# A change to a kernel

A Trainium2 kernel in raw Bass. Each change is traced through the code before it is run; then its result is given, and at the end why.

## The inputs

The reference program's inputs, by name, type and shape:

~~~text
L0_attn_x: float32 [8, 512, 128]
L0_attn_wq: float32 [128, 128]
L0_attn_bq: float32 [128]
L0_attn_wk: float32 [128, 128]
L0_attn_bk: float32 [128]
L0_attn_wv: float32 [128, 128]
L0_attn_bv: float32 [128]
L0_attn_wc: float32 [128, 128]
L0_attn_bc: float32 [128]
L0_ffn_router_w: float32 [8, 128]
L0_ffn_router_b: float32 [8]
L0_ffn_experts_inter: float32 [7, 128, 512]
L0_ffn_experts_out: float32 [7, 512, 128]
L1_attn_Wq: float32 [128, 128]
L1_attn_bq: float32 [128]
L1_attn_Wk: float32 [128, 128]
L1_attn_bk: float32 [128]
L1_attn_Wv: float32 [128, 128]
L1_attn_bv: float32 [128]
L1_attn_Wo: float32 [128, 128]
L1_attn_bo: float32 [128]
L1_ffn_signatures_raw: float32 [64, 128]
L1_ffn_knot_values: float32 [8]
L1_ffn_temperature: float32 [1]
L1_ffn_compress_w1: float32 [128, 32]
L1_ffn_compress_b1: float32 [32]
L1_ffn_compress_w2: float32 [32, 2]
L1_ffn_compress_b2: float32 [2]
L1_ffn_spline_w1: float32 [64, 2, 16]
L1_ffn_spline_b1: float32 [64, 16]
L1_ffn_spline_w2: float32 [64, 16, 1]
L1_ffn_spline_b2: float32 [64, 1]
L1_ffn_directions: float32 [64, 128]
L1_ffn_norm_gamma: float32 [128]
L1_ffn_norm_beta: float32 [128]
L1_ffn_output_scale: float32 [1]
L2_attn_Wq: float32 [128, 1024]
L2_attn_Wk: float32 [128, 1024]
L2_attn_Wv: float32 [128, 1024]
L2_attn_Wo: float32 [1024, 128]
L2_attn_bo: float32 [128]
L2_ffn_W: float32 [32, 128, 128]
L2_ffn_b: float32 [32, 128]
L2_ffn_ids: int32 [8]
L2_ffn_weights: float32 [8]
L3_attn_Wq: float32 [128, 128]
L3_attn_bq: float32 [128]
L3_attn_Wk: float32 [128, 128]
L3_attn_bk: float32 [128]
L3_attn_Wv: float32 [128, 128]
L3_attn_bv: float32 [128]
L3_ffn_gate_w: float32 [8, 128]
L3_ffn_w_up: float32 [8, 128, 512]
L3_ffn_w_down: float32 [8, 512, 128]
~~~

## The kernel

This version passes the check below. Parts that the changes do not touch are left out, as marked.

~~~python
from collections import namedtuple
from contextlib import ExitStack
import numpy as np
import concourse.bass as bass
import concourse.mybir as mybir
F32 = mybir.dt.float32
BF16 = mybir.dt.bfloat16
I32 = mybir.dt.int32
ALU = mybir.AluOpType
ACT = mybir.ActivationFunctionType
AX = mybir.AxisListType
P = 128
D = 128
B, L = 8, 512
TB = L // P
NT = B * TB
BT = 4
NB = 4
WT = NB * TB
EPS = 1e-5
KINDS = 8
class Chain:
    def __init__(self, eng, sem):
        self.eng, self.sem, self.n = eng, sem, 0
    def __call__(self, ins):
        ins.then_inc(self.sem, 1)
        self.n += 1
        self.eng.wait_ge(self.sem, self.n)
    def free(self, ins):
        ins.then_inc(self.sem, 1)
        self.n += 1
# ... lines 32 to 34 left out
ALL_SEMS = Shared()
def semaphores(nc, names):
    for n in names.split():
        if n not in ALL_SEMS.made:
            ALL_SEMS.made[n] = ALL_SEMS.ctx.enter_context(nc.semaphore(n))
    return namedtuple("Semaphores", names)(*[ALL_SEMS.made[n] for n in names.split()])
def clear(nc, s):
    cleared = range(min(h.num for h in s), max(h.num for h in s) + 1)
    assert set(cleared) <= {h.num for h in ALL_SEMS.made.values()}
    nc.all_engine_barrier(sems_to_clear=cleared)
NORM_SEMS = "v_chain g_chain a_chain p_chain var_ready rstd_ready xn_ready xnT_psum xnT_ready "
class Norm:
    def __init__(self, nc, ctx, G, s, tag, psum=None, n=1):
        sb = lambda name, shape, dt=F32: ctx.enter_context(nc.sbuf_tensor(f"{tag}_{name}", shape, dt))
        self.nc, self.G, self.s = nc, G, s
# ... lines 50 to 57 left out
        self.psum = [psum] if psum is not None else [
            ctx.enter_context(nc.psum_tensor(f"{tag}_psT{i}", [P, L], F32))[:] for i in range(min(n, 2))]
# ... lines 60 to 77 left out
    def scale(self, dve, turn, src=None, dst=None):
        src, dst = (self.xb, self.xn) if src is None else (src, dst)
        dve.wait_ge(self.s.rstd_ready, turn)
        for t in range(self.tiles):
            dve.tensor_scalar(dst[:, t, :], src[:, t, :], self.mv[:, t, 0:1], self.rstd[:, t:t + 1],
                              ALU.subtract, ALU.mult).then_inc(self.s.xn_ready, 1)
    def gpsimd(self, pool, turn=1):
        pool.wait_ge(self.s.var_ready, turn)
# ... lines 86 to 96 left out
        for k in range(self.n):
            act.wait_ge(self.s.xnT_psum, k + 1)
            act.activation(self.xnT[:, k * L:(k + 1) * L], self.psum[k % len(self.psum)], ACT.Copy).then_inc(self.s.xnT_ready, 1)
def setup(nc, ctx, inp):
    sb = lambda n, shape, dt=F32: ctx.enter_context(nc.sbuf_tensor(n, shape, dt))
# ... lines 102 to 117 stand in the diff
                pool.memset(G.x[:, NT:, :], 0.0).then_inc(s.cleared, 1)
                pool.memset(G.ident[:], 0.0).then_inc(s.cleared, 1)
                pool.wait_ge(s.cleared, 3)
                pool.affine_select(out=G.ident[:], in_=G.ident[:], compare_op=ALU.not_equal, fill=1.0,
                                   base=0, pattern=[[-1, P]], channel_multiplier=1).then_inc(s.made, 1)
# ... lines 123 to 129 stand in the diff
        s = semaphores(nc, "stored")
        with nc.Block() as block:
            @block.sync
            def _(sp):
                for q in range(4):
                    sp.dma_start(out.rearrange("b (t p) d -> p (b t) d", p=P)[
# ... lines 136 to 183 stand in the diff
        N = Norm(nc, ctx, G, s, tag, n=NB)
        y = [ctx.enter_context(nc.psum_tensor(f"{tag}_ps_y{i}", [P, TB, D], F32)) for i in range(2)]
        t1 = ctx.enter_context(nc.sbuf_tensor(tag + "_t", [P, WT, D], F32))
        with nc.Fori(0, B // NB) as b:
            with nc.Block() as block:
# ... lines 189 to 201 left out
                def _(pool):
                    N.gpsimd(pool)
                @block.scalar
                def _(act):
                    N.scalar(act)
# ... lines 207 to 218 left out
def row_layout(w):
    return w.partition_broadcast(P)
def top2_mask(do, dve, T, probs, mask, n):
# ... lines 222 to 226 left out
    do(dve.tensor_tensor(T.gt, pj, pe_, ALU.is_gt))
    do(dve.tensor_tensor(T.gt, T.gt, T.eq, ALU.add))
    do(dve.tensor_reduce(mask, T.gt, AX.X, ALU.add))
    do(dve.tensor_scalar(mask, mask, 2.0, None, ALU.is_lt))
def softmax_rows(do, dve, act_signal, probs, logits, m, n):
# ... lines 232 to 284 stand in the diff
    with ExitStack() as ctx:
        sb = lambda n, shape, dt=F32: ctx.enter_context(nc.sbuf_tensor(f"{tag}_{n}", shape, dt))
        s = semaphores(nc, NORM_SEMS + "logits_psum shifted exp_ready y_ready y_used")
        ps_l = ctx.enter_context(nc.psum_tensor(tag + "_ps_l", [P, 512], F32))
        psT = ctx.enter_context(nc.psum_tensor(tag + "_psT", [P, L], F32))
# ... lines 290 to 293 left out
        acc = sb("acc", [P, WT, D])
        T = RankTiles(eq=sb("eq", [P, WT, E, E])[:], gt=sb("gt", [P, WT, E, E])[:], before=G.before[:])
        with nc.Fori(0, B // NB) as b:
# ... lines 297 to 337 left out
                def _(pool):
                    N.gpsimd(pool)
                @block.scalar
                def _(act):
                    N.scalar(act)
                    act.wait_ge(s.shifted, 1)
                    act.activation(probs[:], probs[:], ACT.Exp).then_inc(s.exp_ready, 1)
# ... lines 345 to 358 left out
                                             G.M[:, 4 * h:4 * h + 4, :], start=True, stop=True)
                        last.then_inc(s.y_ready, 1)
            clear(nc, s)
def capacity_experts_prepare(nc, ctx, G, inp):
    sb = lambda n, shape, dt=F32: ctx.enter_context(nc.sbuf_tensor(n, shape, dt))
# ... lines 364 to 387 stand in the diff
    C = I // P
    CAP = -(-B * L // KINDS)
    with ExitStack() as ctx:
        sb = lambda n, shape, dt=F32: ctx.enter_context(nc.sbuf_tensor(f"{tag}_{n}", shape, dt))
        xnT_all = sb("xnT_all", [D, B * L])
# ... lines 393 to 396 left out
        with ExitStack() as own:
            s = semaphores(nc, NORM_SEMS + "logits_psum shifted exp_ready")
            N = Norm(nc, own, G, s, tag, n=NB)
            so = lambda n, shape, dt=F32: own.enter_context(nc.sbuf_tensor(f"{tag}_{n}", shape, dt))
# ... lines 401 to 403 left out
            T = RankTiles(eq=so("eq", [P, WT, KINDS, KINDS])[:], gt=so("gt", [P, WT, KINDS, KINDS])[:],
                          before=G.before[:])
# ... lines 406 to 435 left out
                    def _(pool):
                        N.gpsimd(pool)
                    @block.scalar
                    def _(act):
                        N.scalar(act)
                        act.wait_ge(s.xnT_ready, NB)
                        act.activation(xnT_all[:, bass.ds(b * (NB * L), NB * L)], N.xnT[:], ACT.Copy).then_inc(s.a_chain, 1)
                        act.wait_ge(s.shifted, 1)
                        act.activation(probs[:], probs[:], ACT.Exp).then_inc(s.exp_ready, 1)
                    @block.tensor
                    def _(pe):
                        N.tensor(pe)
                        pe.wait_ge(s.xnT_ready, NB)
                        for t in range(WT):
                            last = pe.matmul(ps_l[:, t * KINDS:(t + 1) * KINDS], N.xnT[:, t * P:(t + 1) * P],
                                             G.routerT[:], start=True, stop=True)
                        last.then_inc(s.logits_psum, 1)
                clear(nc, s)
        with ExitStack() as own:
            so = lambda n, shape, dt=F32: own.enter_context(nc.sbuf_tensor(f"{tag}_{n}", shape, dt))
# ... lines 456 to 464 left out
                def _(sp):
                    sp.dma_start(Wi[:], inp["L0_ffn_experts_inter"].rearrange("e d i -> d e i")
                                 ).then_inc(s.experts_loaded, 16)
                    sp.dma_start(Wo[:], inp["L0_ffn_experts_out"].rearrange("e (c p) d -> p e c d", p=P)
                                 ).then_inc(s.experts_loaded, 16)
                    sp.wait_ge(s.experts_loaded, 32)
                    sp.wait_ge(s.rows_ready, 8)
                    sp.dma_start(rows_dram, rows[:]).then_inc(s.rows_stored, 16)
                    sp.wait_ge(s.rows_stored, 16)
# ... lines 474 to 513 left out
        with ExitStack() as own:
            so = lambda n, shape, dt=F32: own.enter_context(nc.sbuf_tensor(f"{tag}_{n}", shape, dt))
            s = semaphores(nc, "weights_here up_psum hidden_ready hidden_used sumT_ready "
                                    "out_psum v_chain x_here")
            up = own.enter_context(nc.psum_tensor(tag + "_ps_up", [P, C, 512], F32))
# ... lines 519 to 524 left out
            with nc.Fori(0, n_batches) as b:
                with nc.Block() as block:
                    @block.sync
                    def _(sp):
                        for e in range(E):
                            sp.dma_start(weight[:, e, :], rows_dram[e, bass.ds(b * L, L)].partition_broadcast(P)
                                         ).then_inc(s.weights_here, 16)
                        sp.wait_ge(s.weights_here, 16 * E)
                    @block.scalar
                    def _(act):
                        act.activation(xm[:], xnT_all[:, bass.ds(b * L, L)], ACT.Copy).then_inc(s.x_here, 1)
                        act.wait_ge(s.hidden_used, E * C)
                        act.activation(sumT[:], sumT_ps[:], ACT.Copy).then_inc(s.sumT_ready, 1)
                    @block.tensor
                    def _(pe):
                        def hidden_of(e, c):
                            if e >= 1:
                                pe.wait_ge(s.hidden_ready, (e - 1) * C + c + 1)
# ... lines 543 to 547 left out
                        for e in range(E):
                            for c in range(C):
                                if e + 1 < E:
                                    hidden_of(e + 1, c)
                                pe.wait_ge(s.hidden_ready, e * C + c + 1)
# ... lines 553 to 560 left out
                    def _(dve):
                        do = Chain(dve, s.v_chain)
                        for e in range(E):
                            dve.wait_ge(s.weights_here, 16 * E)
                            for c in range(C):
                                dve.wait_ge(s.up_psum, e * C + c + 1)
                                if e >= 2:
                                    dve.wait_ge(s.hidden_used, (e - 2) * C + c + 1)
# ... lines 569 to 573 left out
                        do(dve.tensor_tensor(G.x[:, bass.ds(b * TB, TB), :], out_ps[:], xb[:], ALU.add))
                clear(nc, s)
def segment_attention_prepare(nc, ctx, G, inp):
    sb = lambda n, shape, dt=F32: ctx.enter_context(nc.sbuf_tensor(n, shape, dt))
    G.seg_w = {n: sb(f"seg_{n}", [D, D]) for n in ("wq", "wk", "wv", "wc")}
# ... lines 579 to 601 stand in the diff
    ST = P // SEG
    SCALE = float(np.float32(1.0) / np.sqrt(np.float32(8)))
    with ExitStack() as ctx:
        sb = lambda n, shape, dt=F32: ctx.enter_context(nc.sbuf_tensor(f"{tag}_{n}", shape, dt))
        pb = lambda n, shape: ctx.enter_context(nc.psum_tensor(f"{tag}_ps_{n}", shape, F32))
        s = semaphores(nc, NORM_SEMS + "q_psum k_psum v_psum qk_ready v_ready s_psum sg_psum shifted exp_ready "
# ... lines 608 to 617 left out
        with nc.Fori(0, B) as b:
            with nc.Block() as block:
                @block.vector
                def _(dve):
# ... lines 622 to 627 left out
                    dve.tensor_tensor(v[:], v_ps[:].rearrange("p (t d) -> p t d", d=D),
                                      G.seg_bv[:].unsqueeze(1).to_broadcast([P, TB, D]), ALU.add).then_inc(s.v_ready, 1)
                    dve.tensor_tensor(vg[:], g_ps[0:NS, 0:D], G.seg_bv[0:NS, :], ALU.add).then_inc(s.v_ready, 1)
# ... lines 631 to 642 left out
                    dve.tensor_scalar(sg[:], sg[:], mg[:, 0:1], None, ALU.subtract).then_inc(s.shifted, 1)
# ... lines 644 to 648 left out
                    for i in range(ST):
                        rows = slice(i * SEG, (i + 1) * SEG)
                        dve.tensor_copy(G.seg_P[rows, :, rows], pT[rows]).then_inc(s.p_ready, 1)
# ... lines 652 to 667 left out
                def _(pool):
                    N.gpsimd(pool)
                @block.scalar
                def _(act):
                    N.scalar(act)
                    act.wait_ge(s.q_psum, 1)
                    act.activation(qT[:], q_ps[:], ACT.Identity, bias=G.seg_bq[:, 0:1]).then_inc(s.qk_ready, 1)
                    act.wait_ge(s.k_psum, 1)
                    act.activation(kT[:], k_ps[:], ACT.Identity, bias=G.seg_bk[:, 0:1]).then_inc(s.qk_ready, 1)
# ... lines 677 to 681 left out
                def _(pe):
# ... lines 683 to 705 left out
                    pe.transpose(g_ps[0:NS, 256:256 + NS], sg[:], G.ident[0:NS, 0:NS]).then_inc(s.pgT_psum, 1)
# ... lines 707 to 712 left out
                    last.then_inc(s.out_psum, 1)
            clear(nc, s)
GRID = 16
COMP_H = 32
# ... lines 717 to 780 stand in the diff
        sb = lambda n, shape, dt=F32: ctx.enter_context(nc.sbuf_tensor(f"{tag}_{n}", shape, dt))
        xn_all, route = sb("xn_all", [P, NT, D]), sb("route", [P, NT, NR])
        cl, lo, comp = sb("cl", [P, NT, KINDS]), sb("lo", [P, NT, KINDS]), sb("comp", [P, NT, 2])
        chosen = sb("chosen", [P, NT, KINDS, KINDS])
        with ExitStack() as own:
            s = semaphores(nc, NORM_SEMS + "route_psum")
# ... lines 787 to 792 left out
                    def _(dve):
                        do = Chain(dve, s.v_chain)
                        N.vector(dve, do, b)
                        dve.wait_ge(s.xn_ready, WT)
                        do(dve.tensor_copy(xn_all[:, tiles, :], N.xn[:]))
                    @block.gpsimd
                    def _(pool):
                        N.gpsimd(pool)
                    @block.scalar
                    def _(act):
                        N.scalar(act)
                        for k in range(NB):
                            act.wait_ge(s.route_psum, k + 1)
                            act.activation(route[:, bass.ds(b * WT + k * TB, TB), :], r_ps[k % 2][:, :, 0:NR], ACT.Copy
                                           ).then_inc(s.a_chain, 1)
# ... lines 808 to 820 left out
        with ExitStack() as own:
            so = lambda n, shape, dt=F32: own.enter_context(nc.sbuf_tensor(f"{tag}_{n}", shape, dt))
            s = semaphores(nc, "v_chain to_exp exp_ready pre_gelu gelu_ready pre_tanh tanh_ready")
# ... lines 824 to 892 left out
        with ExitStack() as own:
            so = lambda n, shape, dt=F32: own.enter_context(nc.sbuf_tensor(f"{tag}_{n}", shape, dt))
# ... lines 895 to 905 left out
                    def _(act):
                        act.activation(ch[:], chosen[:, tiles].rearrange("p t c j -> p t (c j)"), ACT.Copy
                                       ).then_inc(s.chosen_here, 1)
                        for k in range(NB):
                            act.wait_ge(s.chosenT_psum, k + 1)
                            act.activation(chT[:, k], chT_ps[k % 2][:], ACT.Copy).then_inc(s.chosenT_ready, 1)
                            act.wait_ge(s.rows_psum, k + 1)
                            act.activation(rows[:, k * TB:(k + 1) * TB], row_ps[k % 2][:, :, 0:T_ALL], ACT.Copy
                                           ).then_inc(s.rows_ready, 1)
# ... lines 915 to 931 left out
                    def _(pool):
                        N.gpsimd(pool)
# ... lines 934 to 964 left out
H, W8 = 16, 8
LANE = 64
SHIFT = 6 * W8
PRODUCTS = (("h", "h"), ("h", "m"), ("m", "h"), ("h", "l"), ("l", "h"), ("m", "m"))
def narrow_prepare(nc, ctx, G, inp, k):
    sb = lambda n, shape, dt=F32: ctx.enter_context(nc.sbuf_tensor(f"n{k}_{n}", shape, dt))
    R = f"L{k}_attn_"
    G.nw = sb("w", [D, 3 * D])
    G.nb = sb("b", [P, 3 * D])
    loads = [(G.nw[:, i * D:(i + 1) * D], inp[R + n + ("" if k == 1 else "T")]) for i, n in enumerate(("Wq", "Wk", "Wv"))]
    loads += [(G.nb[:, i * D:(i + 1) * D], row_layout(inp[R + n])) for i, n in enumerate(("bq", "bk", "bv"))]
    if k == 1:
        G.nwo, G.nbo = sb("wo", [D, D]), sb("bo", [P, D])
        G.rope = sb("rope", [P, 2, TB, W8 // 2])
        loads += [(G.nwo[:], inp[R + "Wo"]), (G.nbo[:], row_layout(inp[R + "bo"])), (G.rope[:], inp["rope"])]
    G.lanes = [sb(f"lanes{i}", [P, TB, 2 * H, LANE], BF16) for i in range(2)]
    G.v_pad = [sb(f"v_pad{i}", [P, TB, H, 32]) for i in range(2)]
    with ExitStack() as own:
        s = semaphores(nc, "nw_loaded lanes_cleared lanes_set")
        with nc.Block() as block:
            @block.sync
            def _(sp):
                for to, of in loads:
                    sp.dma_start(to, of).then_inc(s.nw_loaded, 16)
                sp.wait_ge(s.nw_loaded, 16 * len(loads))
# ... lines 990 to 1001 stand in the diff
    QH = 4
    LAG = 2
    PLAG = 2
    HEADS = BT * H
# ... lines 1006 to 1012 left out
    with ExitStack() as ctx:
        sb = lambda n, shape, dt=F32: ctx.enter_context(nc.sbuf_tensor(f"{tag}_{n}", shape, dt))
        pb = lambda n, shape, dt=F32: ctx.enter_context(nc.psum_tensor(f"{tag}_ps_{n}", shape, dt))
        s = semaphores(nc, "v_chain p_chain var_ready rstd_ready xn_ready xnT_psum xnT_ready "
# ... lines 1017 to 1044 left out
        of = lambda part, which: [i for i, pr in enumerate(PRODUCTS) if pr[which] == part]
# ... lines 1046 to 1132 left out
            def _(pe):
                norm_T(pe, 0)
                for t in range(TB):
                    qkv_product(pe, 0, t, True)
            @block.vector
            def _(dve):
                do = Chain(dve, s.v_chain)
                N.statistics(dve, do, slice(0, TB))
                normalise(dve, 0)
                for t in range(TB):
                    add_bias(dve, 0, t)
                rotate_and_scale(dve, do, 0)
                split_high(dve, do, 0, 0, True)
                split_low(dve, do, 0, 0)
            @block.gpsimd
            def _(pool):
                do = Chain(pool, s.p_chain)
                reciprocal_std(pool, 0)
                copy_v(pool, do, 0, 0)
                copy_high(pool, do, 0, 0, 0)
                copy_high(pool, do, 0, 0, 1)
            @block.scalar
            def _(act):
                copy_xnT(act, 0)
# ... lines 1157 to 1455 left out
def wide_prepare(nc, ctx, G, inp):
    sb = lambda n, shape, dt=F32: ctx.enter_context(nc.sbuf_tensor(f"w_{n}", shape, dt))
    I = H * WH
    G.ww = {n: sb(n, [D, I]) for n in ("Wq", "Wk", "Wv")}
    G.wwo, G.wbo = sb("wo", [P, I // P, D]), sb("bo", [P, D])
    G.q_side = [sb(f"q_side{i}", [P, L]) for i in range(4)]
    G.k_side = [sb(f"k_side{i}", [P, L]) for i in range(4)]
    G.hide = sb("hide", [P, P], BF16)
    with ExitStack() as own:
        s = semaphores(nc, "ww_loaded sides_ready")
        with nc.Block() as block:
            @block.sync
            def _(sp):
                for n, w in G.ww.items():
                    sp.dma_start(w[:], inp["L2_attn_" + n]).then_inc(s.ww_loaded, 16)
                sp.dma_start(G.wwo[:], inp["L2_attn_Wo"].rearrange("(c p) d -> p c d", p=P)).then_inc(s.ww_loaded, 16)
                sp.dma_start(G.wbo[:], row_layout(inp["L2_attn_bo"])).then_inc(s.ww_loaded, 16)
                sp.wait_ge(s.ww_loaded, 80)
            @block.gpsimd
            def _(pool):
# ... lines 1476 to 1479 left out
                for t in G.k_side:
                    do(pool.iota(t[PLACE_ROW:PLACE_ROW + 1, :], pattern=[[1, L]], base=0, channel_multiplier=0,
                                 allow_small_or_imprecise_dtypes=True))
                do(pool.affine_select(out=G.hide[:], in_=G.hide[:], compare_op=ALU.is_ge, fill=-1e30, base=0,
                                      pattern=[[-1, P]], channel_multiplier=1))
        clear(nc, s)
def wide_attention(nc, G, tag):
# ... lines 1487 to 1494 left out
    with ExitStack() as ctx:
        sb = lambda n, shape, dt=F32: ctx.enter_context(nc.sbuf_tensor(f"{tag}_{n}", shape, dt))
# ... lines 1497 to 1528 left out
            def _(pe):
                N.tensor(pe)
                pe.wait_ge(s.xnT_ready, 1)
                for n in range(2 * TB):
                    if n:
                        pe.wait_ge(s.v_copied, n)
                    v_product(pe, n, 0)
            @block.vector
            def _(dve):
                do = Chain(dve, s.v_chain)
                N.statistics(dve, do, slice(0, TB))
                N.scale(dve, 1)
                for n in range(2 * TB):
                    copy_v(dve, n, 0)
            @block.gpsimd
            def _(pool):
                N.gpsimd(pool)
            @block.scalar
            def _(act):
                copy_xnT(act, 0, 0)
        clear(nc, s)
        with nc.Fori(0, B // BT) as b:
# ... lines 1551 to 1791 left out
                    copy_out(BT - 1)
            clear(nc, s)
ALL = ("ffn0", "attn0", "ffn0", "ffn1", "attn1", "ffn1", "ffn2", "attn2", "ffn2", "ffn3", "attn3", "ffn3")
def program(nc, inp, out, stages=ALL):
# ... lines 1796 to 1831 stand in the diff
    turned = {"L3_ffn_w_upT": a.pop("L3_ffn_w_up").transpose(0, 2, 1), "L3_ffn_gate_wT": a.pop("L3_ffn_gate_w").T}
    turned["L0_ffn_router_wT"] = a.pop("L0_ffn_router_w").T
    turned |= {f"L0_attn_{n}T": a.pop(f"L0_attn_{n}").T for n in ("wq", "wk", "wv", "wc")}
    turned["L1_ffn_signatures_rawT"] = a.pop("L1_ffn_signatures_raw").T
# ... lines 1836 to 1843 left out
def build(nc, arrays, stages=ALL):
    inp = {k: nc.dram_tensor(k, v.shape, mybir.dt.from_np(v.dtype), kind="ExternalInput").ap()
# ... lines 1846 to 1856 left out
~~~

## The check

Each version is built for the chip and then run in the instruction-level simulator with its race detector on. The run must end, and the outputs must be finite and agree with the reference within bounds. A version can fail by a data race, a semaphore race, a deadlock, NaN or inf, wrong values, a read of memory that it has not written, or a refusal by the build. The simulator fills memory that was never written with NaN and refuses most reads of bytes that still belong to an earlier tile.

## Change 1, to the kernel above

~~~diff
--- before.py
+++ after.py
@@ -102,16 +102,39 @@
     G = Shared()
     G.x, G.minus_half = sb("x", [P, NT + TB, D]), sb("minus_half", [P, NT])
     G.ident, G.ident16 = sb("ident", [P, P]), sb("ident16", [P, P], BF16)
+    G.WcT, G.bcomb = sb("WcT", [D, D]), sb("bcomb", [P, D])
+    G.M, G.gateT = sb("M", [D, KINDS, D]), sb("gateT", [D, KINDS])
+    G.route = sb("route", [D, KINDS + NCT + COMP_H])
+    G.table = sb("table", [NCT, T_ALL])
+    G.knots, G.inv_temp, G.out_scale = sb("knots", [P, KINDS]), sb("inv_temp", [P, 1]), sb("out_scale", [P, 1])
+    G.cb1, G.cw2, G.cb2 = sb("cb1", [P, COMP_H]), sb("cw2", [P, 2, COMP_H]), sb("cb2", [P, 2])
+    G.half_gamma, G.half_beta, G.desc = sb("half_gamma", [P, D]), sb("half_beta", [P, D]), sb("desc", [P, KINDS])
     with ExitStack() as own:
         s = semaphores(nc, "x_loaded cleared made")
+        router, load_router, make_upto = capacity_experts_prepare(nc, ctx, G, inp)
+        segment, load_segment, clear_blocks = segment_attention_prepare(nc, ctx, G, inp)
+        table, make_before = before_table(nc, ctx, G)
+        spline, load_spline, make_order, make_signatures = spline_prepare(nc, own, G, inp)
+        adapters, load_adapters, combine_adapters, turn_adapters = adapters_prepare(nc, own, G, inp)
+        linear, load_linear, multiply_linear, copy_linear = linear_experts_prepare(nc, own, G, inp)
         with nc.Block() as block:
             @block.sync
             def _(sp):
+                load_linear(sp)
+                load_adapters(sp)
+                load_spline(sp)
+                load_router(sp)
+                load_segment(sp)
+                sp.wait_ge(linear.gate_loaded, 16)
+                sp.wait_ge(router.router_loaded, 32)
+                sp.wait_ge(segment.seg_loaded, 128)
+            @block.scalar
+            def _(act):
                 for q in range(4):
-                    sp.dma_start(G.x[:, q * NT // 4:(q + 1) * NT // 4, :],
-                                 inp["L0_attn_x"].rearrange("b (t p) d -> p (b t) d", p=P)[
-                                     :, q * NT // 4:(q + 1) * NT // 4, :]).then_inc(s.x_loaded, 16)
-                sp.wait_ge(s.x_loaded, 64)
+                    act.dma_start(G.x[:, q * NT // 4:(q + 1) * NT // 4, :],
+                                  inp["L0_attn_x"].rearrange("b (t p) d -> p (b t) d", p=P)[
+                                      :, q * NT // 4:(q + 1) * NT // 4, :]).then_inc(s.x_loaded, 16)
+                act.wait_ge(s.x_loaded, 64)
             @block.gpsimd
             def _(pool):
                 pool.memset(G.minus_half[:], -0.5).then_inc(s.cleared, 1)
@@ -123,7 +146,21 @@
                 pool.wait_ge(s.made, 1)
                 pool.tensor_copy(G.ident16[:], G.ident[:]).then_inc(s.made, 1)
                 pool.wait_ge(s.made, 2)
-        clear(nc, s)
+                make_upto(pool)
+                clear_blocks(pool)
+                make_order(pool)
+                make_before(pool)
+            @block.tensor
+            def _(pe):
+                multiply_linear(pe)
+                pe.wait_ge(s.made, 1)
+                turn_adapters(pe)
+            @block.vector
+            def _(dve):
+                make_signatures(dve)
+                combine_adapters(dve)
+                copy_linear(dve)
+        clear(nc, s + router + segment + spline + adapters + linear + table)
     return G
 def store(nc, G, out):
     with ExitStack() as own:
@@ -136,48 +173,40 @@
                         :, q * NT // 4:(q + 1) * NT // 4, :],
                         G.x[:, q * NT // 4:(q + 1) * NT // 4, :]).then_inc(s.stored, 16)
                 sp.wait_ge(s.stored, 64)
-def adapters_prepare(nc, ctx, G, inp):
-    sb = lambda n, shape, dt=F32: ctx.enter_context(nc.sbuf_tensor(n, shape, dt))
+def adapters_prepare(nc, own, G, inp):
     K = inp["L2_ffn_ids"].shape[0]
-    G.WcT, G.bcomb = sb("WcT", [D, D]), sb("bcomb", [P, D])
-    with ExitStack() as own:
-        so = lambda n, shape, dt=F32: own.enter_context(nc.sbuf_tensor(n, shape, dt))
-        s = semaphores(nc, "ids_loaded weights_loaded adapters_loaded sum_chain sum_ready sumT_psum")
-        ids, w = so("ids", [1, K], I32), so("adw", [P, K])
-        Wsel, bsel = so("Wsel", [P, K, D]), so("bsel", [P, K, D])
-        Wsum = so("Wsum", [P, D])
-        psT = own.enter_context(nc.psum_tensor("psW", [P, 512], F32))
-        with nc.Block() as block:
-            @block.sync
-            def _(sp):
-                sp.dma_start(ids[:], inp["L2_ffn_ids"].rearrange("(a k) -> a k", a=1)).then_inc(s.ids_loaded, 16)
-                sp.dma_start(w[:], inp["L2_ffn_weights"].partition_broadcast(P)).then_inc(s.weights_loaded, 16)
-                sp.wait_ge(s.ids_loaded, 16)
-                for k in range(K):
-                    n = sp.value_load(ids[0:1, k:k + 1], min_val=0, max_val=inp["L2_ffn_W"].shape[0] - 1)
-                    sp.dma_start(Wsel[:, k, :], inp["L2_ffn_W"][bass.ds(n, 1)].rearrange("a o i -> (a o) i")
-                                 ).then_inc(s.adapters_loaded, 16)
-                    sp.dma_start(bsel[:, k, :], inp["L2_ffn_b"][bass.ds(n, 1)].rearrange("a o -> (a o)")
-                                 .partition_broadcast(P)).then_inc(s.adapters_loaded, 16)
-                sp.wait_ge(s.adapters_loaded, 32 * K)
-            @block.vector
-            def _(dve):
-                do = Chain(dve, s.sum_chain)
-                dve.wait_ge(s.weights_loaded, 16)
-                dve.wait_ge(s.adapters_loaded, 32 * K)
-                for dst, src in ((Wsum, Wsel), (G.bcomb, bsel)):
-                    do(dve.tensor_scalar(dst[:], src[:, 0, :], w[:, 0:1], None, ALU.mult))
-                    for k in range(1, K):
-                        do(dve.scalar_tensor_tensor(out=dst[:], in0=src[:, k, :], scalar=w[:, k:k + 1],
-                                                    in1=dst[:], op0=ALU.mult, op1=ALU.add))
-                dve.engine_nop().then_inc(s.sum_ready, 1)
-                dve.wait_ge(s.sumT_psum, 1)
-                do(dve.tensor_copy(G.WcT[:], psT[:, 0:D]))
-            @block.tensor
-            def _(pe):
-                pe.wait_ge(s.sum_ready, 1)
-                pe.transpose(psT[:, 0:D], Wsum[:], G.ident[:]).then_inc(s.sumT_psum, 1)
-        clear(nc, s)
+    so = lambda n, shape, dt=F32: own.enter_context(nc.sbuf_tensor(n, shape, dt))
+    s = semaphores(nc, "ids_loaded weights_loaded adapters_loaded sum_chain sum_ready sumT_psum")
+    ids, w = so("ids", [1, K], I32), so("adw", [P, K])
+    Wsel, bsel = so("Wsel", [P, K, D]), so("bsel", [P, K, D])
+    Wsum = so("Wsum", [P, D])
+    psT = own.enter_context(nc.psum_tensor("psW", [P, 512], F32))
+    def load(sp):
+        sp.dma_start(ids[:], inp["L2_ffn_ids"].rearrange("(a k) -> a k", a=1)).then_inc(s.ids_loaded, 16)
+        sp.dma_start(w[:], inp["L2_ffn_weights"].partition_broadcast(P)).then_inc(s.weights_loaded, 16)
+        sp.wait_ge(s.ids_loaded, 16)
+        for k in range(K):
+            n = sp.value_load(ids[0:1, k:k + 1], min_val=0, max_val=inp["L2_ffn_W"].shape[0] - 1)
+            sp.dma_start(Wsel[:, k, :], inp["L2_ffn_W"][bass.ds(n, 1)].rearrange("a o i -> (a o) i")
+                         ).then_inc(s.adapters_loaded, 16)
+            sp.dma_start(bsel[:, k, :], inp["L2_ffn_b"][bass.ds(n, 1)].rearrange("a o -> (a o)")
+                         .partition_broadcast(P)).then_inc(s.adapters_loaded, 16)
+    def combine(dve):
+        do = Chain(dve, s.sum_chain)
+        dve.wait_ge(s.weights_loaded, 16)
+        dve.wait_ge(s.adapters_loaded, 32 * K)
+        for dst, src in ((Wsum, Wsel), (G.bcomb, bsel)):
+            do(dve.tensor_scalar(dst[:], src[:, 0, :], w[:, 0:1], None, ALU.mult))
+            for k in range(1, K):
+                do(dve.scalar_tensor_tensor(out=dst[:], in0=src[:, k, :], scalar=w[:, k:k + 1],
+                                            in1=dst[:], op0=ALU.mult, op1=ALU.add))
+        dve.engine_nop().then_inc(s.sum_ready, 1)
+        dve.wait_ge(s.sumT_psum, 1)
+        do(dve.tensor_copy(G.WcT[:], psT[:, 0:D]))
+    def turn(pe):
+        pe.wait_ge(s.sum_ready, 1)
+        pe.transpose(psT[:, 0:D], Wsum[:], G.ident[:]).then_inc(s.sumT_psum, 1)
+    return s, load, combine, turn
 def adapters_ffn(nc, G, tag):
     with ExitStack() as ctx:
         s = semaphores(nc, NORM_SEMS + "y_ready y_used")
@@ -232,53 +261,42 @@
     do(dve.tensor_reduce(m, logits, AX.X, ALU.max))
     dve.tensor_tensor(probs, logits, m.unsqueeze(2).to_broadcast([P, n, KINDS]), ALU.subtract
                       ).then_inc(act_signal, 1)
-def linear_experts_prepare(nc, ctx, G, inp):
-    sb = lambda n, shape, dt=F32: ctx.enter_context(nc.sbuf_tensor(n, shape, dt))
+def linear_experts_prepare(nc, own, G, inp):
     up, down = inp["L3_ffn_w_upT"], inp["L3_ffn_w_down"]
     E, I = up.shape[0], up.shape[1]
     C = I // P
-    G.M, G.gateT = sb("M", [D, E, D]), sb("gateT", [D, E])
-    with ExitStack() as own:
-        s = semaphores(nc, "w_loaded m_psum0 m_psum1 m_copied gate_loaded")
-        upT = own.enter_context(nc.sbuf_tensor("upT", [P, E, C, D], F32))
-        dn = own.enter_context(nc.sbuf_tensor("dn", [P, E, C, D], F32))
-        ps = [own.enter_context(nc.psum_tensor(f"psM{i}", [P, 4, D], F32)) for i in range(2)]
-        with nc.Block() as block:
-            @block.sync
-            def _(sp):
-                for q in range(2):
-                    e = slice(4 * q, 4 * q + 4)
-                    sp.dma_start(upT[:, e], up[e].rearrange("e (c p) d -> p e c d", p=P)).then_inc(s.w_loaded, 16)
-                    sp.dma_start(dn[:, e], down[e].rearrange("e (c p) d -> p e c d", p=P)).then_inc(s.w_loaded, 16)
-                sp.dma_start(G.gateT[:], inp["L3_ffn_gate_wT"]).then_inc(s.gate_loaded, 16)
-                sp.wait_ge(s.gate_loaded, 16)
-            @block.tensor
-            def _(pe):
-                pe.wait_ge(s.w_loaded, 64)
-                for e in range(E):
-                    for c in range(C):
-                        last = pe.matmul(ps[e // 4][:, e % 4, :], upT[:, e, c, :], dn[:, e, c, :],
-                                         start=(c == 0), stop=(c == C - 1))
-                    last.then_inc(s.m_psum0 if e < 4 else s.m_psum1, 1)
-            @block.vector
-            def _(dve):
-                for i, sem in enumerate((s.m_psum0, s.m_psum1)):
-                    dve.wait_ge(sem, 4)
-                    dve.tensor_copy(G.M[:, 4 * i:4 * i + 4, :], ps[i][:]).then_inc(s.m_copied, 1)
-        clear(nc, s)
+    s = semaphores(nc, "w_loaded m_psum0 m_psum1 m_copied gate_loaded")
+    upT = own.enter_context(nc.sbuf_tensor("upT", [P, E, C, D], F32))
+    dn = own.enter_context(nc.sbuf_tensor("dn", [P, E, C, D], F32))
+    ps = [own.enter_context(nc.psum_tensor(f"psM{i}", [P, 4, D], F32)) for i in range(2)]
+    def load(sp):
+        for q in range(2):
+            e = slice(4 * q, 4 * q + 4)
+            sp.dma_start(upT[:, e], up[e].rearrange("e (c p) d -> p e c d", p=P)).then_inc(s.w_loaded, 16)
+            sp.dma_start(dn[:, e], down[e].rearrange("e (c p) d -> p e c d", p=P)).then_inc(s.w_loaded, 16)
+        sp.dma_start(G.gateT[:], inp["L3_ffn_gate_wT"]).then_inc(s.gate_loaded, 16)
+    def multiply(pe):
+        pe.wait_ge(s.w_loaded, 64)
+        for e in range(E):
+            for c in range(C):
+                last = pe.matmul(ps[e // 4][:, e % 4, :], upT[:, e, c, :], dn[:, e, c, :],
+                                 start=(c == 0), stop=(c == C - 1))
+            last.then_inc(s.m_psum0 if e < 4 else s.m_psum1, 1)
+    def copy(dve):
+        for i, sem in enumerate((s.m_psum0, s.m_psum1)):
+            dve.wait_ge(sem, 4)
+            dve.tensor_copy(G.M[:, 4 * i:4 * i + 4, :], ps[i][:]).then_inc(s.m_copied, 1)
+    return s, load, multiply, copy
 def before_table(nc, ctx, G):
     G.before = ctx.enter_context(nc.sbuf_tensor("before", [P, KINDS, KINDS], F32))
-    with ExitStack() as own:
-        s = semaphores(nc, "ones_set triangle_made")
-        with nc.Block() as block:
-            @block.gpsimd
-            def _(pool):
-                pool.memset(G.before[:], 1.0).then_inc(s.ones_set, 1)
-                pool.wait_ge(s.ones_set, 1)
-                pool.affine_select(out=G.before[:], in_=G.before[:], compare_op=ALU.is_gt, fill=0.0, base=0,
-                                   pattern=[[1, KINDS], [-1, KINDS]], channel_multiplier=0
-                                   ).then_inc(s.triangle_made, 1)
-        clear(nc, s)
+    s = semaphores(nc, "ones_set triangle_made")
+    def make(pool):
+        pool.memset(G.before[:], 1.0).then_inc(s.ones_set, 1)
+        pool.wait_ge(s.ones_set, 1)
+        pool.affine_select(out=G.before[:], in_=G.before[:], compare_op=ALU.is_gt, fill=0.0, base=0,
+                           pattern=[[1, KINDS], [-1, KINDS]], channel_multiplier=0
+                           ).then_inc(s.triangle_made, 1)
+    return s, make
 def linear_experts_ffn(nc, G, tag):
     E = KINDS
     NY = 3
@@ -364,24 +382,19 @@
     G.routerT, G.router_b = sb("routerT", [D, KINDS]), sb("router_b", [P, KINDS])
     G.upto, G.ones = sb("upto", [P, P]), sb("ones", [P, P])
     G.batch_no = sb("batch_no", [P, NT])
-    with ExitStack() as own:
-        s = semaphores(nc, "router_loaded ones_set upto_made")
-        with nc.Block() as block:
-            @block.sync
-            def _(sp):
-                sp.dma_start(G.routerT[:], inp["L0_ffn_router_wT"]).then_inc(s.router_loaded, 16)
-                sp.dma_start(G.router_b[:], row_layout(inp["L0_ffn_router_b"])).then_inc(s.router_loaded, 16)
-                sp.wait_ge(s.router_loaded, 32)
-            @block.gpsimd
-            def _(pool):
-                pool.memset(G.ones[:], 1.0).then_inc(s.ones_set, 1)
-                pool.wait_ge(s.ones_set, 1)
-                pool.affine_select(out=G.upto[:], in_=G.ones[:], compare_op=ALU.is_ge, fill=0.0, base=0,
-                                   pattern=[[1, P]], channel_multiplier=-1).then_inc(s.upto_made, 1)
-                pool.iota(G.batch_no[:], pattern=[[1, B], [0, TB]], base=1, channel_multiplier=0,
-                          allow_small_or_imprecise_dtypes=True).then_inc(s.upto_made, 1)
-                pool.wait_ge(s.upto_made, 2)
-        clear(nc, s)
+    s = semaphores(nc, "router_loaded ones_set upto_made")
+    def load(sp):
+        sp.dma_start(G.routerT[:], inp["L0_ffn_router_wT"]).then_inc(s.router_loaded, 16)
+        sp.dma_start(G.router_b[:], row_layout(inp["L0_ffn_router_b"])).then_inc(s.router_loaded, 16)
+    def make(pool):
+        pool.memset(G.ones[:], 1.0).then_inc(s.ones_set, 1)
+        pool.wait_ge(s.ones_set, 1)
+        pool.affine_select(out=G.upto[:], in_=G.ones[:], compare_op=ALU.is_ge, fill=0.0, base=0,
+                           pattern=[[1, P]], channel_multiplier=-1).then_inc(s.upto_made, 1)
+        pool.iota(G.batch_no[:], pattern=[[1, B], [0, TB]], base=1, channel_multiplier=0,
+                  allow_small_or_imprecise_dtypes=True).then_inc(s.upto_made, 1)
+        pool.wait_ge(s.upto_made, 2)
+    return s, load, make
 def capacity_experts_ffn(nc, G, inp, tag):
     E = KINDS - 1
     I = inp["L0_ffn_experts_inter"].shape[2]
@@ -579,23 +592,18 @@
     G.seg_bq, G.seg_bk = sb("seg_bq", [D, 1]), sb("seg_bk", [D, 1])
     G.seg_bv, G.seg_bc = sb("seg_bv", [P, D]), sb("seg_bc", [P, D])
     G.seg_P = sb("seg_P", [P, TB, P])
-    with ExitStack() as own:
-        s = semaphores(nc, "seg_loaded seg_cleared")
-        with nc.Block() as block:
-            @block.sync
-            def _(sp):
-                for n, w in G.seg_w.items():
-                    sp.dma_start(w[:], inp[f"L0_attn_{n}T"]).then_inc(s.seg_loaded, 16)
-                sp.dma_start(G.seg_bq[:], inp["L0_attn_bq"].rearrange("(d a) -> d a", a=1)).then_inc(s.seg_loaded, 16)
-                sp.dma_start(G.seg_bk[:], inp["L0_attn_bk"].rearrange("(d a) -> d a", a=1)).then_inc(s.seg_loaded, 16)
-                sp.dma_start(G.seg_bv[:], row_layout(inp["L0_attn_bv"])).then_inc(s.seg_loaded, 16)
-                sp.dma_start(G.seg_bc[:], row_layout(inp["L0_attn_bc"])).then_inc(s.seg_loaded, 16)
-                sp.wait_ge(s.seg_loaded, 128)
-            @block.gpsimd
-            def _(pool):
-                pool.memset(G.seg_P[:], 0.0).then_inc(s.seg_cleared, 1)
-                pool.wait_ge(s.seg_cleared, 1)
-        clear(nc, s)
+    s = semaphores(nc, "seg_loaded seg_cleared")
+    def load(sp):
+        for n, w in G.seg_w.items():
+            sp.dma_start(w[:], inp[f"L0_attn_{n}T"]).then_inc(s.seg_loaded, 16)
+        sp.dma_start(G.seg_bq[:], inp["L0_attn_bq"].rearrange("(d a) -> d a", a=1)).then_inc(s.seg_loaded, 16)
+        sp.dma_start(G.seg_bk[:], inp["L0_attn_bk"].rearrange("(d a) -> d a", a=1)).then_inc(s.seg_loaded, 16)
+        sp.dma_start(G.seg_bv[:], row_layout(inp["L0_attn_bv"])).then_inc(s.seg_loaded, 16)
+        sp.dma_start(G.seg_bc[:], row_layout(inp["L0_attn_bc"])).then_inc(s.seg_loaded, 16)
+    def make(pool):
+        pool.memset(G.seg_P[:], 0.0).then_inc(s.seg_cleared, 1)
+        pool.wait_ge(s.seg_cleared, 1)
+    return s, load, make
 def segment_attention(nc, G, tag):
     SEG = 32
     NS = L // SEG
@@ -717,64 +725,52 @@
 NCT = KINDS * KINDS
 T_W1, T_B1, T_W2, T_B2, T_DIR = 0, 2 * GRID, 3 * GRID, 4 * GRID, 4 * GRID + 1
 T_ALL = T_DIR + D
-def spline_prepare(nc, ctx, G, inp):
-    sb = lambda n, shape, dt=F32: ctx.enter_context(nc.sbuf_tensor(n, shape, dt))
-    G.route = sb("route", [D, KINDS + NCT + COMP_H])
-    G.table = sb("table", [NCT, T_ALL])
-    G.knots, G.inv_temp, G.out_scale = sb("knots", [P, KINDS]), sb("inv_temp", [P, 1]), sb("out_scale", [P, 1])
-    G.cb1, G.cw2, G.cb2 = sb("cb1", [P, COMP_H]), sb("cw2", [P, 2, COMP_H]), sb("cb2", [P, 2])
-    G.half_gamma, G.half_beta, G.desc = sb("half_gamma", [P, D]), sb("half_beta", [P, D]), sb("desc", [P, KINDS])
-    with ExitStack() as own:
-        s = semaphores(nc, "sp_loaded sp_chain desc_made")
-        raw = own.enter_context(nc.sbuf_tensor("raw", [D, NCT], F32))
-        q, neg, sm = (own.enter_context(nc.sbuf_tensor(n, [D, NCT], F32)) for n in ("sq", "sneg", "ssum"))
-        R = "L1_ffn_"
-        loads = [
-            (raw[:], inp[R + "signatures_rawT"]), (G.route[:, KINDS + NCT:], inp[R + "compress_w1"]),
-            (G.table[:, T_W1:T_B1], inp[R + "spline_w1"].rearrange("n i g -> n (i g)")),
-            (G.table[:, T_B1:T_W2], inp[R + "spline_b1"]),
-            (G.table[:, T_W2:T_B2], inp[R + "spline_w2"].rearrange("n g o -> n (g o)")),
-            (G.table[:, T_B2:T_DIR], inp[R + "spline_b2"]), (G.table[:, T_DIR:], inp[R + "directions"]),
-            (G.knots[:], row_layout(inp[R + "knot_values"])), (G.inv_temp[:], row_layout(inp[R + "temperature"])),
-            (G.cb1[:], row_layout(inp[R + "compress_b1"])),
-            (G.cw2[:].rearrange("p i h -> p (i h)"), row_layout(inp[R + "compress_w2T"].rearrange("i h -> (i h)"))),
-            (G.cb2[:], row_layout(inp[R + "compress_b2"])), (G.half_gamma[:], row_layout(inp[R + "norm_gamma"])),
-            (G.half_beta[:], row_layout(inp[R + "norm_beta"])), (G.out_scale[:], row_layout(inp[R + "output_scale"])),
-        ]
-        with nc.Block() as block:
-            @block.sync
-            def _(sp):
-                for to, of in loads:
-                    sp.dma_start(to, of).then_inc(s.sp_loaded, 16)
-                sp.wait_ge(s.sp_loaded, 16 * len(loads))
-            @block.gpsimd
-            def _(pool):
-                pool.iota(G.desc[:], pattern=[[-1, KINDS]], base=KINDS, channel_multiplier=0,
-                          allow_small_or_imprecise_dtypes=True).then_inc(s.desc_made, 1)
-                pool.wait_ge(s.desc_made, 1)
-            @block.vector
-            def _(dve):
-                do = Chain(dve, s.sp_chain)
-                dve.wait_ge(s.sp_loaded, 16 * len(loads))
-                do(dve.tensor_scalar(q[:], raw[:], 0.3, None, ALU.is_gt))
-                do(dve.tensor_scalar(neg[:], raw[:], -0.3, None, ALU.is_lt))
-                do(dve.tensor_tensor(q[:], q[:], neg[:], ALU.subtract))
-                do(dve.tensor_tensor(q[:], q[:], raw[:], ALU.subtract))
-                do(dve.tensor_tensor(q[:], q[:], raw[:], ALU.add))
-                do(dve.tensor_copy(G.route[:, KINDS:KINDS + NCT], q[:]))
-                qc = q[:].rearrange("d (c j) -> d c j", j=KINDS)
-                acc = sm[:, 0:KINDS]
-                do(dve.tensor_tensor(acc, qc[:, :, 0], qc[:, :, 1], ALU.add))
-                for j in range(2, KINDS):
-                    do(dve.tensor_tensor(acc, acc, qc[:, :, j], ALU.add))
-                do(dve.tensor_scalar(neg[:, 0:KINDS], acc, 0.0, None, ALU.is_lt))
-                do(dve.tensor_scalar(acc, acc, 0.0, None, ALU.is_gt))
-                do(dve.tensor_tensor(G.route[:, 0:KINDS], acc, neg[:, 0:KINDS], ALU.subtract))
-                do(dve.tensor_scalar(G.inv_temp[:], G.inv_temp[:], 1e-6, None, ALU.add))
-                do(dve.reciprocal(G.inv_temp[:], G.inv_temp[:]))
-                do(dve.tensor_scalar(G.half_gamma[:], G.half_gamma[:], 0.5, None, ALU.mult))
-                do(dve.tensor_scalar(G.half_beta[:], G.half_beta[:], 0.5, None, ALU.mult))
-        clear(nc, s)
+def spline_prepare(nc, own, G, inp):
+    s = semaphores(nc, "sp_loaded sp_chain desc_made")
+    raw = own.enter_context(nc.sbuf_tensor("raw", [D, NCT], F32))
+    q, neg, sm = (own.enter_context(nc.sbuf_tensor(n, [D, NCT], F32)) for n in ("sq", "sneg", "ssum"))
+    R = "L1_ffn_"
+    loads = [
+        (raw[:], inp[R + "signatures_rawT"]), (G.route[:, KINDS + NCT:], inp[R + "compress_w1"]),
+        (G.table[:, T_W1:T_B1], inp[R + "spline_w1"].rearrange("n i g -> n (i g)")),
+        (G.table[:, T_B1:T_W2], inp[R + "spline_b1"]),
+        (G.table[:, T_W2:T_B2], inp[R + "spline_w2"].rearrange("n g o -> n (g o)")),
+        (G.table[:, T_B2:T_DIR], inp[R + "spline_b2"]), (G.table[:, T_DIR:], inp[R + "directions"]),
+        (G.knots[:], row_layout(inp[R + "knot_values"])), (G.inv_temp[:], row_layout(inp[R + "temperature"])),
+        (G.cb1[:], row_layout(inp[R + "compress_b1"])),
+        (G.cw2[:].rearrange("p i h -> p (i h)"), row_layout(inp[R + "compress_w2T"].rearrange("i h -> (i h)"))),
+        (G.cb2[:], row_layout(inp[R + "compress_b2"])), (G.half_gamma[:], row_layout(inp[R + "norm_gamma"])),
+        (G.half_beta[:], row_layout(inp[R + "norm_beta"])), (G.out_scale[:], row_layout(inp[R + "output_scale"])),
+    ]
+    def load(sp):
+        for to, of in loads:
+            sp.dma_start(to, of).then_inc(s.sp_loaded, 16)
+    def make(pool):
+        pool.iota(G.desc[:], pattern=[[-1, KINDS]], base=KINDS, channel_multiplier=0,
+                  allow_small_or_imprecise_dtypes=True).then_inc(s.desc_made, 1)
+        pool.wait_ge(s.desc_made, 1)
+    def signatures(dve):
+        do = Chain(dve, s.sp_chain)
+        dve.wait_ge(s.sp_loaded, 16 * len(loads))
+        do(dve.tensor_scalar(q[:], raw[:], 0.3, None, ALU.is_gt))
+        do(dve.tensor_scalar(neg[:], raw[:], -0.3, None, ALU.is_lt))
+        do(dve.tensor_tensor(q[:], q[:], neg[:], ALU.subtract))
+        do(dve.tensor_tensor(q[:], q[:], raw[:], ALU.subtract))
+        do(dve.tensor_tensor(q[:], q[:], raw[:], ALU.add))
+        do(dve.tensor_copy(G.route[:, KINDS:KINDS + NCT], q[:]))
+        qc = q[:].rearrange("d (c j) -> d c j", j=KINDS)
+        acc = sm[:, 0:KINDS]
+        do(dve.tensor_tensor(acc, qc[:, :, 0], qc[:, :, 1], ALU.add))
+        for j in range(2, KINDS):
+            do(dve.tensor_tensor(acc, acc, qc[:, :, j], ALU.add))
+        do(dve.tensor_scalar(neg[:, 0:KINDS], acc, 0.0, None, ALU.is_lt))
+        do(dve.tensor_scalar(acc, acc, 0.0, None, ALU.is_gt))
+        do(dve.tensor_tensor(G.route[:, 0:KINDS], acc, neg[:, 0:KINDS], ALU.subtract))
+        do(dve.tensor_scalar(G.inv_temp[:], G.inv_temp[:], 1e-6, None, ALU.add))
+        do(dve.reciprocal(G.inv_temp[:], G.inv_temp[:]))
+        do(dve.tensor_scalar(G.half_gamma[:], G.half_gamma[:], 0.5, None, ALU.mult))
+        do(dve.tensor_scalar(G.half_beta[:], G.half_beta[:], 0.5, None, ALU.mult))
+    return s, load, make, signatures
 def spline_ffn(nc, G, tag):
     NR = KINDS + NCT + COMP_H
     with ExitStack() as ctx:
@@ -990,12 +986,17 @@
             @block.gpsimd
             def _(pool):
                 do = Chain(pool, s.lanes_cleared)
+                do.free(pool.memset(G.v_pad[0][:], 0.0))
+                do(pool.memset(G.v_pad[1][:], 0.0))
                 for i in range(2):
-                    do.free(pool.memset(G.lanes[i][:], 0.0))
-                    do(pool.memset(G.v_pad[i][:], 0.0))
+                    do(pool.memset(G.v_pad[i][:, :, :, W8], 1.0))
+            @block.vector
+            def _(dve):
+                do = Chain(dve, s.lanes_set)
+                do.free(dve.memset(G.lanes[0][:], 0.0))
+                do(dve.memset(G.lanes[1][:], 0.0))
                 for i in range(2):
-                    do.free(pool.memset(G.lanes[i][:, :, H:, SHIFT:SHIFT + 3], 1.0))
-                    do(pool.memset(G.v_pad[i][:, :, :, W8], 1.0))
+                    do(dve.memset(G.lanes[i][:, :, H:, SHIFT:SHIFT + 3], 1.0))
         clear(nc, s)
 def narrow_attention(nc, G, k, tag):
     once = k == 1
@@ -1796,36 +1797,26 @@
     with ExitStack() as ctx:
         ALL_SEMS.ctx, ALL_SEMS.made = ctx, {}
         G = setup(nc, ctx, inp)
-        before_table(nc, ctx, G)
         for n, stage in enumerate(stages):
+            tag = f"s{n}"
             if stage == "ffn0":
-                if stage not in stages[:n]:
-                    capacity_experts_prepare(nc, ctx, G, inp)
-                capacity_experts_ffn(nc, G, inp, f"s{n}")
+                capacity_experts_ffn(nc, G, inp, tag)
             elif stage == "attn0":
-                with ExitStack() as own:
-                    segment_attention_prepare(nc, own, G, inp)
-                    segment_attention(nc, G, f"s{n}")
+                segment_attention(nc, G, tag)
             elif stage == "ffn1":
-                if stage not in stages[:n]:
-                    spline_prepare(nc, ctx, G, inp)
-                spline_ffn(nc, G, f"s{n}")
+                spline_ffn(nc, G, tag)
             elif stage in ("attn1", "attn3"):
                 with ExitStack() as own:
                     narrow_prepare(nc, own, G, inp, int(stage[-1]))
-                    narrow_attention(nc, G, int(stage[-1]), f"s{n}")
+                    narrow_attention(nc, G, int(stage[-1]), tag)
             elif stage == "attn2":
                 with ExitStack() as own:
                     wide_prepare(nc, own, G, inp)
-                    wide_attention(nc, G, f"s{n}")
+                    wide_attention(nc, G, tag)
             elif stage == "ffn2":
-                if stage not in stages[:n]:
-                    adapters_prepare(nc, ctx, G, inp)
-                adapters_ffn(nc, G, f"s{n}")
+                adapters_ffn(nc, G, tag)
             elif stage == "ffn3":
-                if stage not in stages[:n]:
-                    linear_experts_prepare(nc, ctx, G, inp)
-                linear_experts_ffn(nc, G, f"s{n}")
+                linear_experts_ffn(nc, G, tag)
         store(nc, G, out)
 def layout(inputs):
     a = {k: np.ascontiguousarray(v) for k, v in inputs.items()}
~~~

### Trace

1. The diff, hunk by hunk.
 - `setup`: allocates persistent `G.WcT`, `G.bcomb`, `G.M`, `G.gateT`, `G.route`, `G.table`, `G.knots` and others. It calls six prepare functions and runs their loads and makes in one block, with the x loads moved to ACT and one `clear` at the end.
 - `adapters_prepare`, `linear_experts_prepare`, `before_table`, `capacity_experts_prepare`, `segment_attention_prepare`, `spline_prepare`: each loses its block and `clear`, and returns semaphores and closures.
 - `narrow_prepare`: `G.lanes` memsets go from Pool to DVE on `lanes_set`; `G.v_pad` stays on Pool on `lanes_cleared`.
 - `program`: the per-stage prepare calls go, except those of `narrow_prepare` and `wide_prepare`; `segment` tensors become persistent.

2. Allocation order. Tensors on `ctx` (capacity, segment, `G.before`) come before the `own` tensors `raw`, `sq`, `ids`, `Wsel`, `upT`, `dn`, and everything of spline, adapters and linear that must persist is allocated ahead at the top of `setup`. So the temporary tensors lie on top and are given back first. PSUM inside `own`: `psW` is [P, 512] F32, one bank; `psM0` and `psM1` are 4*128*4 = 2048 bytes, one bank each. Three of eight banks.

3. Space. Persistent growth in later stages includes four seg weights of 512 bytes (2048), `seg_bv` and `seg_bc` (1024), `seg_P` 4*128*4 = 2048 and two 4-byte columns: about 5 KiB. The totals of the stages depend on left-out lines, so no sum can be formed.

4. Does SP, PE or DVE deadlock in the merged block? SP: `load_linear` issues five DMAs. `load_adapters` waits `ids_loaded` 16, met by its own first DMA, then issues the rest. `load_spline`, `load_router` and `load_segment` only issue. PE: `pe.wait_ge(s.w_loaded, 64)` is met by four DMAs; `multiply` waits for no DVE copy. Then `made` 1 comes from Pool, and `sum_ready` from DVE. DVE: `make_signatures` waits `sp_loaded` 16*15 = 240; `combine` raises `sum_ready` through `engine_nop` after its chain, then waits `sumT_psum`, which PE supplies after `multiply`. Then `copy` waits for 4 on each `m_psum`, already on the way. No cycle.

5. Is `G.ident` complete when PE transposes? Its `affine_select` carries `.then_inc(s.made, 1)`, and `pe.wait_ge(s.made, 1)` precedes `turn_adapters(pe)`. The later `tensor_copy` to `ident16` only reads `ident`. `Wsum` is ordered by the chain and `sum_ready`. `psT` is read after `sumT_psum`. Closed.

6. Are the removed end waits replaced? `sp_loaded` 240 and `adapters_loaded` 32*K are waited on DVE, `w_loaded` 64 on PE, `gate_loaded` 16, `router_loaded` 32 and `seg_loaded` 128 at the end of SP (4 weights + 4 biases = 8 DMAs, 128). ACT waits `x_loaded` 64 for its four loads; a DMA from ACT is legal, since the Trainium skill's DMA page makes HWDGE issue from SP or ACT. The x loads cover tiles 0 to 31 and the Pool memset `G.x[:, NT:, :]` covers 32 to 35: disjoint.

7. The semaphores are named, not private: `if n not in ALL_SEMS.made` means one name gives one semaphore. Do two sets merged into the block share a name? `x_loaded cleared made`; `router_loaded ones_set upto_made`; `seg_loaded seg_cleared`; `ones_set triangle_made`; `sp_loaded sp_chain desc_made`; `ids_loaded weights_loaded adapters_loaded sum_chain sum_ready sumT_psum`; `w_loaded m_psum0 m_psum1 m_copied gate_loaded`. One name repeats: `ones_set`, in `capacity_experts_prepare` and `before_table`. Before the change a `clear` lay between the two uses.

8. Pool by hand, in the order `make_upto`, `clear_blocks`, `make_order`, `make_before`.
 - `pool.memset(G.ones[:], 1.0).then_inc(s.ones_set, 1)` takes `ones_set` from 0 to 1; `pool.wait_ge(s.ones_set, 1)` is met by that memset alone. The select into `upto` is therefore ordered.
 - `clear_blocks` ends on `seg_cleared` 1, `make_order` on `desc_made` 1. Neither touches `ones_set`.
 - `pool.memset(G.before[:], 1.0).then_inc(s.ones_set, 1)` will take it from 1 to 2 at completion. The next line, `pool.wait_ge(s.ones_set, 1)`, is already true with the old value 1.
 - `pool.affine_select(out=G.before[:], in_=G.before[:], ...)` then reads and writes the same [P, 8, 8] bytes with no wait on the memset's completion.

9. Does Pool's queue order the pair by itself? The Trainium skill's GPSIMD page says consecutive Pool instructions are no barrier between the Q7 cores, and that completion gates only what waits on the semaphore. Here each core reads its own 16 partitions, so stale bytes on silicon are less likely than across cores. That page's warning concerns partitions of a different core, and it does not promise completion of the earlier write for the same core either. For the race detector, nothing expresses an order between the memset's write and the select's read and write: the only semaphore edge comes from the `G.ones` memset. So this is an unordered write-read and write-write pair on `G.before`.

10. Could it count as a semaphore fault instead? In `make_before` the threshold 1 was reached by an increment that Pool itself had already waited for, so the wait is met deterministically, and the second increment only raises the value. The final `clear` follows an all-engine barrier. The damage is the missing memory order.

11. `clear(nc, s + router + ... + table)`: tuples concatenate; the repeated `ones_set` does no harm to min and max, and the assertion only needs every number in the range to be one of the made semaphores. All names are created here consecutively, at the first use of `semaphores`.

12. `narrow_prepare`. DVE: `do.free` on `lanes[0]` makes n = 1, `do` on `lanes[1]` makes n = 2 and waits 2, which needs both memsets. Then the ones writes wait 3 and 4. Pool: `v_pad` likewise 2, then 3 and 4. `lanes_set` and `lanes_cleared` are separate, and the buffers are disjoint between the engines. A memset to SBUF is an ordinary DVE operation. Closed.

13. Ranking. The certain finding is step 8: on every schedule the wait is satisfied before the `G.before` memset is issued, so it orders nothing. It lies in `setup`, ahead of every stage. The space of step 3 cannot be formed and is a small remainder. The forecast is a data race on `G.before`, between the Pool memset and the in-place `affine_select`.

Verdict before the run: it fails with a data race (chance of passing: 6 in 100).

### Result

The version failed with a data race.

~~~text
RaceCondition: Single-core race (core 0)
READ(before) without proper synchronization with prior op WRITE(before) which is Pool instruction #16, but this READ is only synchronized with Pool instructions through #15.
Prior Instruction I-268 :  PL Memset wait:S[desc_made]>=1 out=[dt.float32@before_set:[[64, 128], [1, 64]]] mode=Const constant=1065353216  update:S[ones_set]++1
Current Instruction I-270 :  PL TensorScalarAffineSelect wait:S[ones_set]>=1 out=[dt.float32@before_set:[[64, 128], [1, 64]]] in=[R[Pool_zero], dt.float32@before_set:[[64, 128], [1, 64]]] base=0 pattern=[[1, 8], [-1, 8]] channel_multiplier=0 compare_op=AluOpType.is_gt fill_value=nan  update:S[triangle_made]++1
~~~

## Trying a fix

Step 8 found this fault. Memset I-268 on `before` is Pool instruction #16 and raises `ones_set`, yet select I-270 waits only for `ones_set` >= 1, which the `G.ones` memset already supplied, so that wait does not cover #16 and the select is synchronised only through #15. A semaphore of its own makes that wait count the right memset.

~~~diff
--- before.py
+++ after.py
@@ -290,8 +290,8 @@
 def before_table(nc, ctx, G):
     G.before = ctx.enter_context(nc.sbuf_tensor("before", [P, KINDS, KINDS], F32))
-    s = semaphores(nc, "ones_set triangle_made")
+    s = semaphores(nc, "before_ones triangle_made")
     def make(pool):
-        pool.memset(G.before[:], 1.0).then_inc(s.ones_set, 1)
-        pool.wait_ge(s.ones_set, 1)
+        pool.memset(G.before[:], 1.0).then_inc(s.before_ones, 1)
+        pool.wait_ge(s.before_ones, 1)
         pool.affine_select(out=G.before[:], in_=G.before[:], compare_op=ALU.is_gt, fill=0.0, base=0,
                            pattern=[[1, KINDS], [-1, KINDS]], channel_multiplier=0
~~~

`before_ones` starts at 0 and only the `G.before` memset raises it, so the wait for 1 holds the select until that write has landed, whatever the order of the Pool calls. The seven sets of the merged block then share no name. One more semaphore is made, inside the range that `clear` covers. The remaining risk is a second fault behind this early race, in a later stage or in left-out lines. Chance of passing: 90 in 100.

The patched version passed the check.

The run confirms the cause: with `before_ones` the race is gone and no second fault shows behind it; the patched version was not run on a chip. The patch cures the fault. It adds only the order that the in-place select needs and gives up nothing: the merged block and its single `clear` stay. A wait for 2 on the shared `ones_set` would also do in this Pool order, but no run tested it.

## Why change 1 failed

The deciding rule comes from the code: `if n not in ALL_SEMS.made` makes one name one semaphore, so a wait protects a pair only if its threshold cannot be reached before the producer completes. Before the change each prepare had its own block and `clear(nc, s)`, so each count began at 0.

On a chip the harm is unclear. Both operands start at partition 0, so each core reads what it wrote, while the Trainium skill's GPSIMD page warns of partitions that a different core wrote.

The trace in hindsight. Steps 7 and 8 decided it and hold: the repeated name, then the count that an earlier user left behind. Recounted: 15 spline loads give 240, 8 segment DMAs give 128, the linear load issues 5 DMAs, and the segment tensors add 5128 bytes. The result settles step 10's question: the checker reports the read of `before`, not the semaphore. Step 3 left the space total open because of left-out lines; the patched version, which keeps those allocations, builds and passes.

To carry over. When prepare blocks that look up semaphores by name are merged into one block with one clear at the end, list every name the blocks share, and check that no wait's threshold can be reached by the other users' increments without those of the producers it waits for.
